# A change to a kernel

A Trainium2 kernel in raw Bass. Each change is traced through the code before it is run; then its result is given, and at the end why.

## The inputs

From the reference program:

~~~python
kernel_name = 'mk_adaln_d1_jaxref_r4_3fa73c'
~~~

The reference program's inputs, by name, type and shape:

~~~text
L0_attn_h_t: float32 [4, 1024, 256]
L0_attn_W_DQ: float32 [256, 32]
L0_attn_b_DQ: float32 [32]
L0_attn_W_UQ: float32 [32, 1024]
L0_attn_b_UQ: float32 [1024]
L0_attn_W_DKV: float32 [256, 32]
L0_attn_b_DKV: float32 [32]
L0_attn_W_UK: float32 [32, 1024]
L0_attn_b_UK: float32 [1024]
L0_attn_W_UV: float32 [32, 1024]
L0_attn_b_UV: float32 [1024]
L0_attn_W_QR: float32 [32, 256]
L0_attn_b_QR: float32 [256]
L0_attn_W_KR: float32 [256, 32]
L0_attn_b_KR: float32 [32]
L0_attn_W_O: float32 [1024, 256]
L0_attn_b_O: float32 [256]
L0_ffn_router_w: float32 [8, 256]
L0_ffn_w1: float32 [8, 256, 1024]
L0_ffn_b1: float32 [8, 1024]
L0_ffn_w2: float32 [8, 1024, 256]
L0_ffn_b2: float32 [8, 256]
L0_c: float32 [4, 256]
L0_wmod: float32 [256, 1536]
~~~

## The kernel

This version passes the check below. Parts that the changes do not touch are left out, as marked.

~~~python
from contextlib import ExitStack
import numpy as np
import concourse.bass as bass
from concourse import mybir
fp32 = mybir.dt.float32
fp16 = mybir.dt.float16
bf16 = mybir.dt.bfloat16
i32 = mybir.dt.int32
u32 = mybir.dt.uint32
ALU = mybir.AluOpType
ACT = mybir.ActivationFunctionType
AX = mybir.AxisListType
P = 128
B, S, D = 4, 1024, 256
H, DK, DC, DR = 8, 128, 32, 32
E, F = 8, 1024
N = B * S
CAP = -(-3 * N // (2 * E))
KD = D // P
ST = S // P
NT = N // P
SLOTS = E * CAP
ET = CAP // P
FT = F // P
HALF = 512
LR = DC + DR
QROWS = 3 * DC + 2
SCALE = float(DK + DR) ** -0.5
# ... lines 29 to 42 stand in the diff
    kept_gates = nc.dram_tensor("kept_gates", [B, 4 * D], fp32).ap()
    ctx = ExitStack()
    with ctx:
        def sem(name):
            return ctx.enter_context(nc.semaphore(name))
        def sb(scope, name, shape, dt=fp32):
            return scope.enter_context(nc.sbuf_tensor(name, shape, dt))
        def ps(scope, name, shape, dt=fp32):
            return scope.enter_context(nc.psum_tensor(name, shape, dt))
        ident = sb(ctx, "ident", [P, P])
        ident16 = sb(ctx, "ident16", [P, P], fp16)
        upto16 = sb(ctx, "upto16", [P, P], fp16)
        ones16 = sb(ctx, "ones16", [P, P], fp16)
        mod = sb(ctx, "mod", [P, B, 4, D])
        GA, SB_, CB, GB = range(4)
        proj = sb(ctx, "proj", [P, KD, D])
        attn_bias = sb(ctx, "attn_bias", [P, D])
        cols = sb(ctx, "cols", [P, 96])
        b1T = cols[:, 0:64].rearrange("p (e f) -> p e f", e=E)
        rwT = cols[:, 64:80].rearrange("p (e k) -> p k e", e=E)
        rev = sb(ctx, "rev", [P, E])
# ... lines 64 to 72 stand in the diff
            eng.wait_ge(const_v, 1)
            for sm, value in waits:
                eng.wait_ge(sm, value)
        inner = ExitStack()
        KA = sb(inner, "KA", [P, N], fp16)
        CQ = sb(inner, "CQ", [QROWS + 1, 2, N], fp16)
        KX = sb(inner, "KX", [QROWS + 1, KRING, S], fp16)
        VV = sb(inner, "VV", [P, NT, VP], fp16)
        V32 = sb(inner, "V32", [P, NT, DC + 1])
# ... lines 82 to 85 left out
        projb = latents.enter_context(nc.sbuf_tensor("projb", [P, B, KD, D], fp32, side="right"))
        one = ExitStack()
        GROUP = 4
        NG = NT // GROUP
        xs = x1
        wk = sb(one, "wk", [P, KD, P])
        wq = sb(one, "wq", [P, KD, 3 * DC])
        bk = sb(one, "bk", [P, 1])
        bq = sb(one, "bq", [3 * DC, 1])
        uq = sb(one, "uq", [QROWS, H * DK])
        qr = sb(one, "qr", [QROWS, H, DR])
        ukv = sb(one, "ukv", [2 * DC, H * DK])
        rows = sb(one, "rows", [96, P])
# ... lines 99 to 105 stand in the diff
        shift_row = sb(one, "shift_row", [B, 2 * D])
        gate_row = sb(one, "gate_row", [B, 4, D])
        shiftT = sb(one, "shiftT", [P, 4, B])
# ... lines 109 to 115 stand in the diff
        rstd = sb(one, "rstd", [P, NT])
        nmr = sb(one, "nmr", [P, NT])
        xn = sb(one, "xn", [P, 4, GROUP, D])
        hT = sb(one, "hT", [P, 2, KD, S])
        sign = sb(one, "sign", [B, 2, D])
        size = sb(one, "size", [B, 2, D])
        gbias = sb(one, "gbias", [P, D])
        t_ps = [ps(one, f"t_ps{n}", [P, HALF]) for n in range(3)]
# ... lines 124 to 132 left out
        const_p = sem("const_p")
# ... lines 134 to 158 left out
        SHIFT, COLUMNS, GATES, UQ, UKV, PROJ, BIAS, FOLD, SIDE = 0, 1, 2, 4, 6, 7, 9, 10, 12
        GATE_STEPS = 5
        with nc.Block() as block:
            @block.sync
            def _(sp):
# ... lines 164 to 186 left out
                    load_x(g)
                sp.wait_ge(gate_steps, GATE_STEPS)
                sp.dma_start(kept_gates, gate_row[:].rearrange("b m d -> b (m d)")).then_inc(gates_kept, 16)
# ... lines 190 to 200 stand in the diff
                    ac.dma_start(dst, src).then_inc(sm, 16)
                load(rows[80:88, :], c.rearrange("b (k p) -> (b k) p", p=P), rows_in)
                load(rows[88:96, :], b_UV.rearrange("(h d) -> h d", d=DK), rows_in)
# ... lines 204 to 255 left out
            def _(pool):
                nc.gpsimd.memset(ident[:], 0.0).then_inc(const_p, 1)
                nc.gpsimd.memset(ident16[:], 0.0).then_inc(const_p, 1)
                nc.gpsimd.memset(upto16[:], 1.0).then_inc(const_p, 1)
                pool.wait_ge(const_p, 3)
                for m in (ident, ident16):
                    nc.gpsimd.affine_select(out=m[:], in_=m[:], compare_op=ALU.not_equal, fill=1.0, base=0,
                                            pattern=[[-1, P]], channel_multiplier=1).then_inc(const_p, 1)
                nc.gpsimd.affine_select(out=upto16[:], in_=upto16[:], compare_op=ALU.is_ge, fill=0.0, base=0,
                                        pattern=[[1, P]], channel_multiplier=-1).then_inc(const_p, 1)
# ... lines 266 to 271 stand in the diff
                def power(g):
# ... lines 273 to 303 stand in the diff
                        nc.vector.bn_stats(stats[:, n, :], xs[:, n, :]).then_inc(ln_v, 1)
                    v.wait_ge(ln_v, g * (2 * GROUP) + GROUP)
                    for n in range(GROUP * g, GROUP * (g + 1)):
                        nc.vector.bn_aggr(mv[:, n, :], stats[:, n, :]).then_inc(ln_v, 1)
                    v.wait_ge(ln_v, (g + 1) * (2 * GROUP))
                    at = slice(g * GROUP, (g + 1) * GROUP)
                    nc.vector.tensor_scalar(vare[:, at], mv[:, at, 1], EPS, None, ALU.add).then_inc(ln_var, 1)
                def shift_of(g):
                    at = slice(g * GROUP, (g + 1) * GROUP)
                    v.wait_ge(ln_rstd, g + 1)
                    nc.vector.scalar_tensor_tensor(nmr[:, at], mv[:, at, 0], -1.0, rstd[:, at], ALU.mult, ALU.mult).then_inc(ln_shift, 1)
                def side_out(n):
                    v.wait_ge(side_ready, n + 1)
                    bank = t_ps[2]
                    if n == SHIFT:
                        nc.vector.tensor_copy(shift_row[:], bank[0:B, :]).then_inc(side_done, 1)
                    elif n == COLUMNS:
                        nc.vector.tensor_copy(shiftT[:, 0:2, :], bank[:, 0:2 * B].rearrange("p (m b) -> p m b", b=B)).then_inc(shift_done, 1)
# ... lines 322 to 354 left out
                def keys_low(b):
                    at = slice(b * S, (b + 1) * S)
# ... lines 357 to 359 left out
                def queries_low(b):
                    at = slice(b * S, (b + 1) * S)
# ... lines 362 to 364 left out
                def take_values(b):
                    v.wait_ge(v_ready, b + 1)
                    tiles = slice(b * ST, (b + 1) * ST)
# ... lines 368 to 406 left out
                nc.vector.tensor_copy(bvrep[:], cols[:, 88:96].unsqueeze(2).broadcast_to([P, H, P])).then_inc(cols_done, 1)
# ... lines 408 to 412 left out
                take_values(0)
                spread(6)
                v.wait_ge(const_p, 9)
# ... lines 416 to 421 stand in the diff
                side_out(PROJ)
                side_out(PROJ + 1)
                shift_of(7)
# ... lines 425 to 440 left out
            def _(te):
                mm = nc.tensor.matmul
                def turn(g):
                    te.wait_ge(ln_xn, GROUP * g + GROUP)
                    for k in range(KD):
# ... lines 446 to 449 left out
                        for t in range(GROUP):
                            last = nc.tensor.transpose(t_ps[k][:, t * P:(t + 1) * P],
                                                       xn[:, g % 4, t, k * P:(k + 1) * P], ident[:])
                        last.then_inc(xT_ready, 1)
                def latent(b, which):
# ... lines 455 to 459 left out
                    for g in range(2):
                        if which == 0:
                            te.wait_ge(hT_ready, 4 * b + 2 * g + 2)
                        for k in range(KD):
                            last = mm(o[0:m, g * HALF:(g + 1) * HALF], w[:, k, :], hT[:, b % 2, k, g * HALF:(g + 1) * HALF],
                                      start=k == 0, stop=k == KD - 1)
                    last.then_inc(kq_ready, 1)
                def values(b):
# ... lines 468 to 470 left out
                    for t in range(ST):
                        last = nc.tensor.transpose(v_ps[:, t, :], KA[:, b * S + t * P:b * S + (t + 1) * P], ident16[:])
                    last.then_inc(v_ready, 1)
                def side(n):
# ... lines 475 to 483 left out
                    if n == COLUMNS:
                        for m in range(4):
                            last = nc.tensor.transpose(bank[:, m * B:(m + 1) * B], shift_row[:, m * P:(m + 1) * P], ident[0:B, 0:B])
                    elif n < UQ:
                        c = 0 if n == SHIFT else n - GATES + 1
                        for k in range(KD):
                            last = mm(bank[0:B, :], silc[:, :, k], wm[:, k, c * HALF:(c + 1) * HALF], start=k == 0, stop=k == KD - 1)
                    elif n < UKV:
                        for h in range(4):
                            last = nc.tensor.transpose(bank[:, h * P:h * P + QROWS], uq[:, (4 * (n - UQ) + h) * DK:(4 * (n - UQ) + h + 1) * DK],
                                                       ident[0:QROWS, 0:QROWS])
                    elif n == UKV:
                        for h in range(H):
                            last = nc.tensor.transpose(bank[:, h * 2 * DC:(h + 1) * 2 * DC], ukv[:, h * DK:(h + 1) * DK],
                                                       ident[0:2 * DC, 0:2 * DC])
                    elif n >= FOLD:
                        for i in range(4):
                            h = 4 * (n - FOLD) + i
                            at = slice(i * P, i * P + QROWS)
                            for r in (0, LR):
                                mm(bank[r:r + DC, at], ukvT[:, h, 0:DC], uqT[:, h, 0:QROWS], start=True, stop=True)
                                last = mm(bank[r + DC:r + LR, at], qr[:, h, :], ident[0:QROWS, 0:QROWS], start=True, stop=True)
# ... lines 506 to 553 left out
        o_n = latents.enter_context(nc.sbuf_tensor("o_n", [P, NT, D], fp32, side="right"))
# ... lines 555 to 599 left out
        with nc.Block() as block:
# ... lines 601 to 718 left out
            def _(v):
# ... lines 720 to 730 left out
                def keys_low(n, f):
                    v.wait_ge(kh_done, 2 * n + f + 1)
                    at = KX[LR:QROWS - 1, n % KRING, f * HALF:(f + 1) * HALF]
# ... lines 734 to 753 left out
        four = ExitStack()
# ... lines 755 to 759 left out
        w2l = sb(four, "w2l", [P, 2, FT, D], fp16)
# ... lines 761 to 764 left out
        w1_high = sem("w1_high")
        w2_high = sem("w2_high")
        w1_low = sem("w1_low")
# ... lines 768 to 777 stand in the diff
        mv3 = sb(three, "mv3", [P, NT, 2])
        var3 = sb(three, "var3", [P, NT])
        rstd3 = sb(three, "rstd3", [P, NT])
        top = sb(three, "top", [P, ST])
        below = sb(three, "below", [P, ST, E])
        ex = sb(three, "ex", [P, ST, E])
        ranked = sb(three, "ranked", [P, ST, E])
        best = sb(three, "best", [P, ST])
        onehot = sb(three, "onehot", [P, ST, E], fp16)
        seen = sb(three, "seen", [P, E])
        earlier = sb(three, "earlier", [P, E], fp16)
        picked = sb(three, "picked", [P, ST, E])
        pos = sb(three, "pos", [P, ST])
        start_of = sb(three, "start_of", [P, ST])
        kept = sb(three, "kept", [P, ST])
# ... lines 793 to 803 stand in the diff
        x1_done = sem("x1_done")
        stat3 = sem("stat3")
        mean3 = sem("mean3")
# ... lines 807 to 809 left out
        divided = sem("divided")
        modulated = sem("modulated")
        turned = sem("turned")
        turned_out = sem("turned_out")
        logits = sem("logits")
# ... lines 815 to 848 stand in the diff
                sp.dma_start(w2f[:], w2_e[1]).then_inc(w2_in, 16)
            @block.scalar
            def _(ac):
                def stage_heads(n):
                    ac.wait_ge(o_turned, n + 1)
                    if n >= 2:
                        ac.wait_ge(projected, n - 1)
                    nc.scalar.activation(stage[:, n % 2, :, :], oT_ps[n % 2][:], ACT.Copy).then_inc(staged, 1)
# ... lines 857 to 863 stand in the diff
                        ac.wait_ge(logits, n - 1)
                    nc.scalar.activation(hsT[:, n % 2, :, :], tr_ps[n % 2][:], ACT.Copy).then_inc(turned_out, 1)
                def exponentials(b):
                    ac.wait_ge(route, b * NROUTE + R_BELOW)
                    if b:
                        ac.wait_ge(route, (b - 1) * NROUTE + R_TOTAL)
                    nc.scalar.activation(ex[:], below[:], ACT.Exp).then_inc(exps3, 1)
                def weight(n):
                    b = n // ST
                    ac.wait_ge(route, b * NROUTE + R_GATE)
                    if b >= 2:
                        ac.wait_ge(gates_out[b % 2], 16)
                    nc.scalar.activation(gb_row[:, b % 2, n % ST, :], mod[:, b, GB, :], ACT.Copy,
                                         scale=gate_of[:, n:n + 1]).then_inc(weighted, 1)
                stage_heads(0)
                for g, j, n in rounds():
                    if n + 1 < NT:
                        stage_heads(n + 1)
                    if 0 <= n - TURN_LAG - 1 < NT:
                        take_turned(n - TURN_LAG - 1)
                    if 0 <= n - SCALE_LAG < NT:
# ... lines 885 to 893 stand in the diff
                ac.wait_ge(w2_in, 16)
                nc.scalar.activation(w2h[:, 0], w2f[:], ACT.Copy).then_inc(w2_high, 1)
            @block.gpsimd
            def _(pool):
                def power(g):
                    at = slice(g * GROUP, (g + 1) * GROUP)
                    pool.wait_ge(var3_done, g + 1)
# ... lines 901 to 929 stand in the diff
                def residual(n):
                    v.wait_ge(projected, n + 1)
                    V.tensor_tensor(x1[:, n, :], a_ps[n % 2][:, 0:D], x1[:, n, :], ALU.add).then_inc(x1_done, 1)
                def spread(n):
                    v.wait_ge(x1_done, n + 1)
                    V.bn_stats(st3[:, n, :], x1[:, n, :]).then_inc(stat3, 1)
                def moments(n):
                    v.wait_ge(stat3, n + 1)
                    V.bn_aggr(mv3[:, n, :], st3[:, n, :]).then_inc(mean3, 1)
                def variances(g):
                    at = slice(g * GROUP, (g + 1) * GROUP)
                    v.wait_ge(mean3, (g + 1) * GROUP)
# ... lines 942 to 948 stand in the diff
                rev_w = rev[:].unsqueeze(1).broadcast_to([P, ST, E])
                first_w = first_slot[:].unsqueeze(1).broadcast_to([P, ST, E])
                def choose(b):
                    lg_ps = lp_ps[b % 2][:, 0, :, :]
                    at = b * NROUTE
                    v.wait_ge(logits, (b + 1) * ST)
                    V.tensor_reduce(top[:], lg_ps, AX.X, ALU.max).then_inc(route, 1)
                    if b:
                        v.wait_ge(exps3, b)
                    v.wait_ge(route, at + 1)
                    V.tensor_tensor(below[:], lg_ps, wide(top[:]), ALU.subtract).then_inc(route, 1)
                    v.wait_ge(route, at + 2)
                    V.scalar_tensor_tensor(ranked[:], below[:], 0.0, rev_w, ALU.is_equal, ALU.mult).then_inc(route, 1)
                    v.wait_ge(route, at + 3)
                    V.tensor_reduce(best[:], ranked[:], AX.X, ALU.max).then_inc(route, 1)
# ... lines 964 to 971 left out
                def place(b):
                    at = b * NROUTE + 7
                    tiles = slice(b * ST, (b + 1) * ST)
                    v.wait_ge(pos_ready, b + 1)
                    V.tensor_tensor(picked[:], lp_ps[b % 2][:, 1, :, :], onehot[:], ALU.mult).then_inc(route, 1)
                    V.tensor_reduce(seen[:], onehot[:].rearrange("p t e -> p e t"), AX.X, ALU.add).then_inc(route, 1)
                    v.wait_ge(route, at + 1)
                    V.tensor_reduce(pos[:], picked[:], AX.X, ALU.add).then_inc(route, 1)
                    v.wait_ge(route, at + 2)
                    if b:
                        V.tensor_tensor(earlier[:], earlier[:], seen[:], ALU.add).then_inc(route, 1)
                    else:
                        V.tensor_copy(earlier[:], seen[:]).then_inc(route, 1)
                    v.wait_ge(route, at + 3)
                    V.tensor_scalar(kept[:], pos[:], float(CAP), None, ALU.is_le).then_inc(route, 1)
                    V.tensor_tensor(slot_f[:], pos[:], start_of[:], ALU.add).then_inc(route, 1)
                    v.wait_ge(exps3, b + 1)
                    V.tensor_reduce(total[:], ex[:], AX.X, ALU.add).then_inc(route, 1)
                    v.wait_ge(route, at + 6)
                    V.scalar_tensor_tensor(moved[:], slot_f[:], trash[:], kept[:], ALU.subtract, ALU.mult).then_inc(route, 1)
# ... lines 992 to 998 stand in the diff
                    if 0 < n <= NT:
                        moments(n - 1)
# ... lines 1001 to 1003 left out
                    if n < NT:
                        spread(n)
                    if j == 1 and routed_at(g) is not None:
# ... lines 1007 to 1012 stand in the diff
                V.tensor_tensor(w2l[:, 0], w2f[:], w2h[:, 0], ALU.subtract).then_inc(w2_low, 1)
            @block.tensor
            def _(te):
                mm = nc.tensor.matmul
                def turn_heads(n):
                    if n >= 2:
                        te.wait_ge(staged, n - 1)
                    for k in range(KD):
                        last = nc.tensor.transpose(oT_ps[n % 2][:, k, :], o_n[:, n, k * P:(k + 1) * P], ident[:])
                    last.then_inc(o_turned, 1)
                def project(n):
# ... lines 1024 to 1026 left out
                    for a in range(KD):
                        last = mm(a_ps[n % 2][:, 0:D], stage[:, n % 2, a, :], projb[:, n // ST, a, :], start=a == 0, stop=a == KD - 1)
                    last.then_inc(projected, 1)
                def turn(n):
                    te.wait_ge(modulated, n + 1)
# ... lines 1032 to 1044 stand in the diff
                def positions(b):
                    te.wait_ge(route, b * NROUTE + R_ONEHOT)
                    pos_ps = lp_ps[b % 2][:, 1, :, :]
                    flat = pos_ps.rearrange("p t e -> p (t e)")
                    mm(flat, upto16[:], onehot[:].rearrange("p t e -> p (t e)"), start=True, stop=False)
                    if b:
                        mm(pos_ps, ones16[:], earlier[:].unsqueeze(1).broadcast_to([P, ST, E]), start=False, stop=False)
                    for t in range(ST - 1):
# ... lines 1053 to 1058 stand in the diff
                    if n + 2 < NT:
                        turn_heads(n + 2)
                    if n < NT:
                        project(n)
                    if 0 <= n - TURN_LAG - 2 < NT:
                        route_logits(n - TURN_LAG - 2)
                    if 0 <= n - TURN_LAG < NT:
# ... lines 1066 to 1076 stand in the diff
        act_h = sb(four, "act_h", [P, FT, CAP], fp16)
        act_l = sb(four, "act_l", [P, FT, CAP], fp16)
        tb = sb(four, "tb", [P, ET, 2 * D])
        yo = sb(four, "yo", [P, ET, D])
        NW = CAP // 2
        TURNS = KD * ET // 4
        xt_ps = [ps(four, f"xt_ps{n}", [P, HALF]) for n in range(2)]
# ... lines 1084 to 1090 stand in the diff
        up_ready = sem("up_ready")
        gelu_done = sem("gelu_done")
        act_high = sem("act_high")
        act_low = sem("act_low")
        y_ready = sem("y_ready")
        y_based = sem("y_based")
        y_gated = sem("y_gated")
        y_whole = sem("y_whole")
# ... lines 1099 to 1138 stand in the diff
                    nc.gpsimd.indirect_dma_start(
                        out=tb[:, s, :], out_offset=None, in_=tbuf,
                        in_offset=bass.IndirectOffsetOnAxis(ap=who(e, s), axis=0),
                        bounds_check=N - 1, oob_is_err=False).then_inc(gathered, 16)
                def send(e, s):
                    pool.wait_ge(y_whole, ET * e + s + 1)
                    nc.gpsimd.indirect_dma_start(
                        out=out_rows, out_offset=bass.IndirectOffsetOnAxis(ap=who(e, s), axis=0),
                        in_=yo[:, s, :], in_offset=None,
                        bounds_check=N - 1, oob_is_err=False).then_inc(returned[s], 16)
                nc.gpsimd.memset(tb[:], 0.0).then_inc(tb_clear, 1)
                pool.wait_ge(tb_clear, 1)
                pool.wait_ge(tokens_out, 16 * 2 * B)
# ... lines 1152 to 1160 stand in the diff
            def _(ac):
                def rows_high(e, r):
                    ac.wait_ge(xt_ready, TURNS * e + r + 1)
                    nc.scalar.activation(xh[:, e % 2, r * HALF:(r + 1) * HALF], xt_ps[(TURNS * e + r) % 2][:],
                                         ACT.Copy).then_inc(xh_done, 1)
# ... lines 1166 to 1173 left out
                def high(e, f):
                    i = FT * e + f
                    if e:
                        ac.wait_ge(y_ready, ET * e)
                    ac.wait_ge(gelu_done, i + 1)
                    nc.scalar.activation(act_h[:, f, :], act_f[:, i % 3, :], ACT.Copy).then_inc(act_high, 1)
                def up_weights_high(e):
                    ac.wait_ge(w1_in, 16 * (e + 1))
                    nc.scalar.activation(w1h[:, e % 2], w1f[:], ACT.Copy).then_inc(w1_high, 1)
                def down_weights_high(e):
                    ac.wait_ge(w2_in, 16 * (e + 1))
                    nc.scalar.activation(w2h[:, e % 2], w2f[:], ACT.Copy).then_inc(w2_high, 1)
                for r in range(TURNS):
                    rows_high(0, r)
                for e in range(E):
                    gelu(e, 0)
                    for f in range(1, FT):
                        gelu(e, f)
                        high(e, f - 1)
                        if e == 0 and f == 4:
                            up_weights_high(1)
                    high(e, FT - 1)
                    if e + 1 < E:
                        for r in range(TURNS):
# ... lines 1198 to 1202 left out
            def _(v):
                V = nc.vector
                def rows_low(e, r):
                    at = slice(r * HALF, (r + 1) * HALF)
                    v.wait_ge(xh_done, TURNS * e + r + 1)
# ... lines 1208 to 1219 left out
                def base(e, s):
# ... lines 1221 to 1226 left out
                    V.tensor_tensor(yo[:, s, :], y_ps[s % 2][:, 0:D], b2w[:, e % 2, :], ALU.add).then_inc(y_based, 1)
                def gate(e, s):
                    i = ET * e + s
                    if s == 0:
                        v.wait_ge(gathered, 16 * ET * (e + 1))
                    v.wait_ge(y_based, i + 1)
                    V.tensor_tensor(yo[:, s, :], yo[:, s, :], tb[:, s, D:2 * D], ALU.mult).then_inc(y_gated, 1)
                def whole(e, s):
                    i = ET * e + s
                    v.wait_ge(y_gated, i + 1)
                    V.tensor_tensor(yo[:, s, :], yo[:, s, :], tb[:, s, 0:D], ALU.add).then_inc(y_whole, 1)
                for r in range(TURNS):
                    rows_low(0, r)
                for e in range(E):
                    for f in range(FT):
                        low(e, f)
                        if f == (1 if e else 4) and e + 1 < E:
                            up_weights_low(e + 1)
                    if e + 1 < E:
                        rows_low(e + 1, 0)
                        rows_low(e + 1, 1)
                    for s in range(ET):
                        base(e, s)
# ... lines 1250 to 1254 left out
                        whole(e, s)
            @block.tensor
            def _(te):
# ... lines 1258 to 1270 stand in the diff
                    if f == 0:
                        te.wait_ge(xl_done, TURNS * (e + 1))
                        te.wait_ge(w1_low, e + 1)
                    if i >= 2:
                        te.wait_ge(gelu_done, i - 1)
                    for w, x, c in ((w1h, xh, 0), (w1h, xl, 1), (w1l, xh, 2)):
                        for k in range(KD):
                            for n in range(2):
                                last = mm(g_ps4[i % 2][:, n, 0:NW], w[:, u, k, f * P:(f + 1) * P],
                                          x[:, u, k * CAP + n * NW:k * CAP + (n + 1) * NW],
                                          start=c == 0 and k == 0, stop=c == 2 and k == KD - 1)
                    last.then_inc(up_ready, 1)
                def down(e, s):
# ... lines 1284 to 1288 left out
                    for f in range(FT):
                        if s == 0:
                            te.wait_ge(act_low, FT * e + f + 1)
                        for x, w, c in ((act_h, w2h, 0), (act_h, w2l, 1), (act_l, w2h, 2)):
                            last = mm(y_ps[s % 2][:, 0:D], x[:, f, s * P:(s + 1) * P], w[:, u, f, :],
# ... lines 1294 to 1325 left out
~~~

## The check

Each version is built for the chip and then run in the instruction-level simulator with its race detector on. The run must end, and the outputs must be finite and agree with the reference within bounds. A version can fail by a data race, a semaphore race, a deadlock, NaN or inf, wrong values, a read of memory that it has not written, or a refusal by the build. The simulator fills memory that was never written with NaN and refuses most reads of bytes that still belong to an earlier tile.

## Change 1, to the kernel above

~~~diff
--- before.py
+++ after.py
@@ -29,14 +29,14 @@
 EPS = 1e-5
 VC = 2 * DC + 1
 VP = 2 * DC + 2
-ROW = D + 4
-NOBODY = 1 << 20
+BLOCKS = E * ET
 KRING = 4
 def adaln_block(nc, h_t, W_DQ, b_DQ, W_UQ, b_UQ, W_DKV, b_DKV, W_UK, b_UK, W_UV, b_UV, W_QR, b_QR,
                 W_KR, b_KR, W_O, b_O, router_w, w1, b1, w2, b2, c, wmod, out):
     x_tiles = h_t.rearrange("b (t p) d -> p (b t) d", p=P)
     out_tiles = out.rearrange("b (t p) d -> p (b t) d", p=P)
-    xbuf = nc.dram_tensor("xbuf", [SLOTS + P, ROW], fp32).ap()
+    token_rows = nc.dram_tensor("token_rows", [N, D], fp32).ap()
+    token_tiles = token_rows.rearrange("(t p) d -> p t d", p=P)
     tbuf = nc.dram_tensor("tbuf", [N, 2 * D], fp32).ap()
     tbuf_tiles = tbuf.rearrange("(t p) d -> p t d", p=P)
     out_rows = out.rearrange("b s d -> (b s) d")
@@ -64,9 +64,11 @@
         first_slot = sb(ctx, "first_slot", [P, E])
         trash = sb(ctx, "trash", [P, 1])
         minus_half = sb(ctx, "minus_half", [P, ST])
+        lane_of = sb(ctx, "lane_of", [P, P])
+        block_of = sb(ctx, "block_of", [P, BLOCKS])
+        token_parts = sb(ctx, "token_parts", [P, 2, NT], i32)
         x1 = sb(ctx, "x1", [P, NT, D])
         gate_of = sb(ctx, "gate_of", [P, NT])
-        zeroed = sem("zeroed")
         const_v = sem("const_v")
         def wait_apart(eng, *waits):
             waits = [(sm, value if isinstance(value, int) else eng.compute_val(value)) for sm, value in waits]
@@ -99,7 +101,7 @@
         wo = sb(one, "wo", [DK, H, D])
         bo = sb(one, "bo", [1, D])
         wm = sb(one, "wm", [P, KD, 6 * D])
-        iota_i = sb(one, "iota_i", [P, 2 * E + 1], i32)
+        iota_i = sb(one, "iota_i", [P, 2 * E + 1 + P + BLOCKS], i32)
         silc = sb(one, "silc", [P, B, KD])
         bvrep = sb(one, "bvrep", [P, H, P])
         onesrow = sb(one, "onesrow", [1, P])
@@ -109,7 +111,6 @@
         uqT = sb(one, "uqT", [P, H, P])
         ukvT = sb(one, "ukvT", [P, H, 2 * DC])
         G = sb(one, "G", [P, H, QROWS])
-        zeros = sb(one, "zeros", [P, 7, ROW])
         stats = sb(one, "stats", [P, NT, 6])
         mv = sb(one, "mv", [P, NT, 2])
         vare = sb(one, "vare", [P, NT])
@@ -190,11 +191,6 @@
                 sp.wait_ge(gates_kept, 16)
                 sp.dma_start(mod[:].rearrange("p b m d -> p (b m d)"),
                              kept_gates.rearrange("(a b) n -> a (b n)", a=1).broadcast_to([P, B * 4 * D])).then_inc(mod_in, 16)
-                sp.wait_ge(const_v, 3)
-                for n in range((SLOTS + P) // (7 * P)):
-                    sp.dma_start(xbuf[n * 7 * P:(n + 1) * 7 * P, :].rearrange("(p r) d -> p (r d)", p=P),
-                                 zeros[:].rearrange("p r d -> p (r d)")).then_inc(zeroed, 16)
-                sp.wait_ge(zeroed, 16 * ((SLOTS + P) // (7 * P)))
             @block.scalar
             def _(ac):
                 def load(dst, src, sm):
@@ -266,6 +262,11 @@
                 nc.gpsimd.iota(iota_i[:, 0:E], pattern=[[-1, E]], base=E, channel_multiplier=0).then_inc(const_p, 1)
                 nc.gpsimd.iota(iota_i[:, E:2 * E], pattern=[[CAP, E]], base=-1, channel_multiplier=0).then_inc(const_p, 1)
                 nc.gpsimd.iota(iota_i[:, 2 * E:2 * E + 1], pattern=[[0, 1]], base=SLOTS, channel_multiplier=1).then_inc(const_p, 1)
+                nc.gpsimd.iota(iota_i[:, 2 * E + 1:2 * E + 1 + P], pattern=[[1, P]], base=0, channel_multiplier=0).then_inc(const_p, 1)
+                nc.gpsimd.iota(iota_i[:, 2 * E + 1 + P:2 * E + 1 + P + BLOCKS], pattern=[[1, BLOCKS]], base=0,
+                               channel_multiplier=0).then_inc(const_p, 1)
+                nc.gpsimd.iota(token_parts[:, 0, :], pattern=[[P, NT]], base=-N, channel_multiplier=0).then_inc(const_p, 1)
+                nc.gpsimd.iota(token_parts[:, 1, :], pattern=[[0, NT]], base=0, channel_multiplier=1).then_inc(const_p, 1)
                 def fill(n, dst, value):
                     pool.wait_ge(const_p, n)
                     nc.gpsimd.memset(dst, value).then_inc(const_p, 1)
@@ -273,31 +274,28 @@
                     at = slice(g * GROUP, (g + 1) * GROUP)
                     pool.wait_ge(ln_var, g + 1)
                     nc.gpsimd.tensor_tensor(rstd[:, at], vare[:, at], minus_half[:, 0:GROUP], ALU.pow).then_inc(ln_rstd, 1)
-                fill(9, ones16[:], 1.0)
-                fill(10, onesrow[:], 1.0)
-                fill(11, VV[:, :, 2 * DC:VP], 1.0)
-                pool.wait_ge(const_p, 12)
+                fill(13, ones16[:], 1.0)
+                fill(14, onesrow[:], 1.0)
+                fill(15, VV[:, :, 2 * DC:VP], 1.0)
+                pool.wait_ge(const_p, 16)
                 pool.wait_ge(const_v, 1)
                 power(0)
                 pool.wait_ge(ln_rstd, 1)
-                fill(12, KX[3 * DC:QROWS + 1, :, :], -1.0)
-                pool.wait_ge(const_p, 13)
+                fill(16, KX[3 * DC:QROWS + 1, :, :], -1.0)
+                pool.wait_ge(const_p, 17)
                 power(1)
                 pool.wait_ge(ln_rstd, 2)
-                fill(13, CQ[3 * DC:QROWS, 0, :], 1.0)
-                pool.wait_ge(const_p, 14)
+                fill(17, CQ[3 * DC:QROWS, 0, :], 1.0)
+                pool.wait_ge(const_p, 18)
                 power(2)
                 pool.wait_ge(ln_rstd, 3)
-                fill(14, V32[:, :, DC:DC + 1], 1.0)
-                pool.wait_ge(const_p, 15)
+                fill(18, V32[:, :, DC:DC + 1], 1.0)
+                pool.wait_ge(const_p, 19)
                 for g in range(3, NG):
                     power(g)
             @block.vector
             def _(v):
                 nc.vector.memset(minus_half[:], -0.5).then_inc(const_v, 1)
-                nc.vector.memset(zeros[:], 0.0).then_inc(const_v, 1)
-                v.wait_ge(const_v, 2)
-                nc.vector.memset(zeros[:].bitcast(i32)[:, :, D:D + 1], NOBODY).then_inc(const_v, 1)
                 def spread(g):
                     v.wait_ge(x_in[g], 16)
                     for n in range(GROUP * g, GROUP * (g + 1)):
@@ -416,6 +414,8 @@
                 nc.vector.tensor_copy(rev[:], iota_i[:, 0:E])
                 nc.vector.tensor_copy(first_slot[:], iota_i[:, E:2 * E])
                 nc.vector.tensor_copy(trash[:], iota_i[:, 2 * E:2 * E + 1])
+                nc.vector.tensor_copy(lane_of[:], iota_i[:, 2 * E + 1:2 * E + 1 + P])
+                nc.vector.tensor_copy(block_of[:], iota_i[:, 2 * E + 1 + P:2 * E + 1 + P + BLOCKS])
                 shift_of(6)
                 keys_low(1)
                 spread(7)
@@ -768,10 +768,23 @@
         w2_low = sem("w2_low")
         tokens_out = sem("tokens_out")
         gates_out = [sem(f"gates_out{n}") for n in range(2)]
-        scattered = sem("scattered")
+        rows_out = sem("rows_out")
+        collected = sem("collected")
+        xb_clear = sem("xb_clear")
+        xb_in = [sem(f"xb_in{n}") for n in range(ET)]
+        xb = sb(four, "xb", [P, ET, D])
+        slot_token = sb(four, "slot_token", [P, BLOCKS], u32)
+        def who(e, s):
+            return slot_token[:, e * ET + s:e * ET + s + 1]
+        def rows_of(e, s):
+            nc.gpsimd.indirect_dma_start(
+                out=xb[:, s, :], out_offset=None, in_=token_rows,
+                in_offset=bass.IndirectOffsetOnAxis(ap=who(e, s), axis=0),
+                bounds_check=N - 1, oob_is_err=False).then_inc(xb_in[s], 16)
+        HS = 3 * ST
         three = ExitStack()
         stage = sb(three, "stage", [P, 2, KD, P])
-        hs = sb(three, "hs", [P, NT, ROW])
+        hs = sb(three, "hs", [P, HS, D])
         gb_row = sb(three, "gb_row", [P, 2, ST, D])
         hsT = sb(three, "hsT", [P, 2, KD, P])
         st3 = sb(three, "st3", [P, NT, 6])
@@ -793,11 +806,17 @@
         slot_f = sb(three, "slot_f", [P, ST])
         moved = sb(three, "moved", [P, ST])
         total = sb(three, "total", [P, ST])
-        to_slot = sb(three, "to_slot", [P, NT], u32)
+        to_slot = sb(three, "to_slot", [P, ST], i32)
+        block_at = sb(three, "block_at", [P, ST], i32)
+        lane_at = sb(three, "lane_at", [P, ST])
+        block_hot = sb(three, "block_hot", [P, ST, BLOCKS], fp16)
+        token_hot = sb(three, "token_hot", [P, 2, ST, BLOCKS], fp16)
+        lane_hot = sb(three, "lane_hot", [P, ST, P], fp16)
         oT_ps = [ps(three, f"oT_ps{n}", [P, KD, P]) for n in range(2)]
         a_ps = [ps(three, f"a_ps{n}", [P, HALF]) for n in range(2)]
         tr_ps = [ps(three, f"tr_ps{n}", [P, KD, P]) for n in range(2)]
-        lp_ps = [ps(three, f"lp_ps{n}", [P, 2, ST, E]) for n in range(2)]
+        lp_ps = [ps(three, f"lp_ps{n}", [P, 3, ST, E]) for n in range(2)]
+        table_f = sb(three, "table_f", [P, 2, BLOCKS])
         o_turned = sem("o_turned")
         staged = sem("staged")
         projected = sem("projected")
@@ -815,34 +834,41 @@
         exps3 = sem("exps3")
         route = sem("route")
         pos_ready = sem("pos_ready")
-        numbered = sem("numbered")
+        lanes_done = sem("lanes_done")
+        tabled = sem("tabled")
         weighted = sem("weighted")
-        NROUTE = 17
-        R_BELOW, R_ONEHOT, R_TOTAL, R_GATE, R_SLOTS = 2, 5, 14, 16, 17
+        NROUTE = 21
+        R_BELOW, R_ONEHOT, R_TOTAL, R_GATE, R_LANES, R_TOKENS = 2, 5, 14, 16, 19, 21
         GROUP = 4
         NG = NT // GROUP
-        SCALE_LAG, TURN_LAG, SCATTER_LAG = 6, 8, 20
+        SCALE_LAG, TURN_LAG, WEIGHT_LAG = 6, 8, 20
         def rounds():
             for g in range(NG + 3):
                 for j in range(GROUP):
                     yield g, j, GROUP * g + j
         def routed_at(g):
             return g // 2 - 2 if g % 2 == 0 and g >= 4 else None
+        def tabled_at(g):
+            return g // 2 - 2 if g % 2 == 1 and g >= 5 else None
         with nc.Block() as block:
             @block.sync
             def _(sp):
                 sp.dma_start(w1f[:], w1_e[0]).then_inc(w1_in, 16)
                 sp.dma_start(w2f[:], w2_e[0]).then_inc(w2_in, 16)
+                def gates(b):
+                    sp.wait_ge(weighted, (b + 1) * ST)
+                    sp.dma_start(tbuf_tiles[:, b * ST:(b + 1) * ST, D:2 * D], gb_row[:, b % 2, :, :]).then_inc(gates_out[b % 2], 16)
                 for b in range(B):
                     tiles = slice(b * ST, (b + 1) * ST)
                     sp.wait_ge(x1_done, (b + 1) * ST)
                     sp.dma_start(out_tiles[:, tiles, :], x1[:, tiles, :]).then_inc(tokens_out, 16)
                     sp.dma_start(tbuf_tiles[:, tiles, 0:D], x1[:, tiles, :]).then_inc(tokens_out, 16)
-                    if b:
-                        sp.wait_ge(weighted, b * ST)
-                        sp.dma_start(tbuf_tiles[:, (b - 1) * ST:b * ST, D:2 * D], gb_row[:, (b - 1) % 2, :, :]).then_inc(gates_out[(b - 1) % 2], 16)
-                sp.wait_ge(weighted, B * ST)
-                sp.dma_start(tbuf_tiles[:, (B - 1) * ST:B * ST, D:2 * D], gb_row[:, (B - 1) % 2, :, :]).then_inc(gates_out[(B - 1) % 2], 16)
+                    if b >= 2:
+                        gates(b - 2)
+                    sp.wait_ge(modulated, (b + 1) * ST)
+                    sp.dma_start(token_tiles[:, tiles, :], hs[:, b * ST % HS:b * ST % HS + ST, :]).then_inc(rows_out, 16)
+                for b in range(B - 2, B):
+                    gates(b)
                 sp.wait_ge(w1_low, 1)
                 sp.dma_start(w1f[:], w1_e[1]).then_inc(w1_in, 16)
                 sp.wait_ge(w2_low, 1)
@@ -857,7 +883,7 @@
                 def divide(n):
                     ac.wait_ge(rstd3_done, n // GROUP + 1)
                     ac.wait_ge(centred, n + 1)
-                    nc.scalar.activation(hs[:, n, 0:D], hs[:, n, 0:D], ACT.Copy, scale=rstd3[:, n:n + 1]).then_inc(divided, 1)
+                    nc.scalar.activation(hs[:, n % HS, :], hs[:, n % HS, :], ACT.Copy, scale=rstd3[:, n:n + 1]).then_inc(divided, 1)
                 def take_turned(n):
                     ac.wait_ge(turned, n + 1)
                     if n >= 2:
@@ -885,9 +911,9 @@
                         divide(n - SCALE_LAG)
                     if j == 1 and routed_at(g) is not None:
                         exponentials(routed_at(g))
-                    if n - SCATTER_LAG >= 0:
-                        weight(n - SCATTER_LAG)
-                for n in range(NT + 3 * GROUP - SCATTER_LAG, NT):
+                    if n - WEIGHT_LAG >= 0:
+                        weight(n - WEIGHT_LAG)
+                for n in range(NT + 3 * GROUP - WEIGHT_LAG, NT):
                     weight(n)
                 ac.wait_ge(w1_in, 16)
                 nc.scalar.activation(w1h[:, 0], w1f[:], ACT.Copy).then_inc(w1_high, 1)
@@ -901,29 +927,27 @@
                     nc.gpsimd.tensor_tensor(rstd3[:, at], var3[:, at], minus_half[:, 0:GROUP], ALU.pow).then_inc(rstd3_done, 1)
                 def modulate(n):
                     pool.wait_ge(divided, n + 1)
-                    nc.gpsimd.tensor_tensor(hs[:, n, 0:D], hs[:, n, 0:D], mod[:, n // ST, SB_, :], ALU.add).then_inc(modulated, 1)
-                def scatter(n):
-                    if n == 0:
-                        pool.wait_ge(numbered, 2)
-                        pool.wait_ge(zeroed, 16 * ((SLOTS + P) // (7 * P)))
-                    if n % ST == 0:
-                        pool.wait_ge(route, n // ST * NROUTE + R_SLOTS)
-                        pool.wait_ge(modulated, n + ST)
-                    nc.gpsimd.indirect_dma_start(
-                        out=xbuf, out_offset=bass.IndirectOffsetOnAxis(ap=to_slot[:, n:n + 1], axis=0),
-                        in_=hs[:, n, :], in_offset=None).then_inc(scattered, 16)
-                nc.gpsimd.memset(hs[:, :, D:ROW], 0.0).then_inc(numbered, 1)
-                pool.wait_ge(numbered, 1)
-                nc.gpsimd.iota(hs[:].bitcast(i32)[:, :, D], pattern=[[P, NT]], base=0, channel_multiplier=1).then_inc(numbered, 1)
+                    nc.gpsimd.tensor_tensor(hs[:, n % HS, :], hs[:, n % HS, :], mod[:, n // ST, SB_, :], ALU.add).then_inc(modulated, 1)
+                def lanes(b):
+                    pool.wait_ge(route, b * NROUTE + R_LANES)
+                    if b:
+                        pool.wait_ge(tabled, b)
+                    nc.gpsimd.tensor_tensor(lane_hot[:], lane_of[:].unsqueeze(1).broadcast_to([P, ST, P]),
+                                            lane_at[:].unsqueeze(2).broadcast_to([P, ST, P]), ALU.is_equal).then_inc(lanes_done, 1)
+                nc.gpsimd.memset(xb[:], 0.0).then_inc(xb_clear, 1)
                 for g, j, n in rounds():
                     if j == 0 and 0 < g <= NG:
                         power(g - 1)
+                    if j == 0 and tabled_at(g) is not None:
+                        lanes(tabled_at(g))
                     if 0 <= n - SCALE_LAG < NT:
                         modulate(n - SCALE_LAG)
-                    if 0 <= n - SCATTER_LAG:
-                        scatter(n - SCATTER_LAG)
-                for n in range(NT + 3 * GROUP - SCATTER_LAG, NT):
-                    scatter(n)
+                lanes(B - 1)
+                pool.wait_ge(xb_clear, 1)
+                pool.wait_ge(rows_out, 16 * B)
+                pool.wait_ge(collected, B)
+                for s in range(ET):
+                    rows_of(0, s)
             @block.vector
             def _(v):
                 V = nc.vector
@@ -942,7 +966,9 @@
                     V.tensor_scalar(var3[:, at], mv3[:, at, 1], EPS, None, ALU.add).then_inc(var3_done, 1)
                 def centre(n):
                     v.wait_ge(mean3, n + 1)
-                    V.scalar_tensor_tensor(hs[:, n, 0:D], x1[:, n, :], mv3[:, n, 0:1], mod[:, n // ST, CB, :],
+                    if n == HS:
+                        v.wait_ge(rows_out, 16)
+                    V.scalar_tensor_tensor(hs[:, n % HS, :], x1[:, n, :], mv3[:, n, 0:1], mod[:, n // ST, CB, :],
                                            ALU.subtract, ALU.mult).then_inc(centred, 1)
                 def wide(ap):
                     return ap.unsqueeze(2).broadcast_to([P, ST, E])
@@ -992,7 +1018,29 @@
                     v.wait_ge(route, at + 7)
                     V.reciprocal(gate_of[:, tiles], total[:]).then_inc(route, 1)
                     v.wait_ge(route, at + 8)
-                    V.tensor_scalar(to_slot[:, tiles], moved[:], trash[:], None, ALU.add).then_inc(route, 1)
+                    V.tensor_scalar(to_slot[:], moved[:], trash[:], None, ALU.add).then_inc(route, 1)
+                    v.wait_ge(route, at + 10)
+                    V.tensor_single_scalar(block_at[:], to_slot[:], 7, ALU.logical_shift_right).then_inc(route, 1)
+                    v.wait_ge(route, at + 11)
+                    if b:
+                        v.wait_ge(lanes_done, b)
+                    V.scalar_tensor_tensor(lane_at[:], block_at[:], -float(P), to_slot[:], ALU.mult, ALU.add).then_inc(route, 1)
+                    if b:
+                        v.wait_ge(tabled, b)
+                    V.tensor_tensor(block_hot[:], block_of[:].unsqueeze(1).broadcast_to([P, ST, BLOCKS]),
+                                    block_at[:].unsqueeze(2).broadcast_to([P, ST, BLOCKS]), ALU.is_equal).then_inc(route, 1)
+                    v.wait_ge(route, at + 13)
+                    V.tensor_tensor(token_hot[:], block_hot[:].unsqueeze(1).broadcast_to([P, 2, ST, BLOCKS]),
+                                    token_parts[:, :, tiles].unsqueeze(3).broadcast_to([P, 2, ST, BLOCKS]), ALU.mult).then_inc(route, 1)
+                def collect(b):
+                    found = lp_ps[b % 2][:, 2, :, :].rearrange("p t e -> p (t e)")[:, 0:BLOCKS]
+                    v.wait_ge(tabled, b + 1)
+                    if b == 0:
+                        V.tensor_scalar(table_f[:, 0, :], found, float(N), None, ALU.add).then_inc(collected, 1)
+                    else:
+                        v.wait_ge(collected, b)
+                        to = table_f[:, b % 2, :] if b < B - 1 else slot_token[:]
+                        V.tensor_tensor(to, found, table_f[:, (b - 1) % 2, :], ALU.add).then_inc(collected, 1)
                 for g, j, n in rounds():
                     if n < NT:
                         residual(n)
@@ -1007,6 +1055,9 @@
                         choose(routed_at(g))
                     if j == 3 and routed_at(g) is not None:
                         place(routed_at(g))
+                    if j == 3 and tabled_at(g) is not None:
+                        collect(tabled_at(g))
+                collect(B - 1)
                 v.wait_ge(w1_high, 1)
                 V.tensor_tensor(w1l[:, 0], w1f[:], w1h[:, 0], ALU.subtract).then_inc(w1_low, 1)
                 v.wait_ge(w2_high, 1)
@@ -1032,13 +1083,14 @@
                     if n >= 2:
                         te.wait_ge(turned_out, n - 1)
                     for k in range(KD):
-                        last = nc.tensor.transpose(tr_ps[n % 2][:, k, :], hs[:, n, k * P:(k + 1) * P], ident[:])
+                        last = nc.tensor.transpose(tr_ps[n % 2][:, k, :], hs[:, n % HS, k * P:(k + 1) * P], ident[:])
                     last.then_inc(turned, 1)
                 def route_logits(n):
                     b, t = n // ST, n % ST
                     te.wait_ge(turned_out, n + 1)
                     if t == 0 and b >= 2:
                         te.wait_ge(route, (b - 1) * NROUTE)
+                        te.wait_ge(collected, b - 1)
                     for k in range(KD):
                         last = mm(lp_ps[b % 2][:, 0, t, :], hsT[:, n % 2, k, :], rwT[:, k, :], start=k == 0, stop=k == KD - 1)
                     last.then_inc(logits, 1)
@@ -1053,6 +1105,15 @@
                         last = mm(pos_ps[:, t + 1:ST, :], ones16[:], onehot[:, t, :].unsqueeze(1).broadcast_to([P, ST - 1 - t, E]),
                                   start=False, stop=t == ST - 2)
                     last.then_inc(pos_ready, 1)
+                def table(b):
+                    te.wait_ge(route, b * NROUTE + R_TOKENS)
+                    te.wait_ge(lanes_done, b + 1)
+                    found = lp_ps[b % 2][:, 2, :, :].rearrange("p t e -> p (t e)")[:, 0:BLOCKS]
+                    for t in range(ST):
+                        for part in range(2):
+                            last = mm(found, lane_hot[:, t, :], token_hot[:, part, t, :],
+                                      start=t == 0 and part == 0, stop=t == ST - 1 and part == 1)
+                    last.then_inc(tabled, 1)
                 turn_heads(0)
                 turn_heads(1)
                 for g, j, n in rounds():
@@ -1066,11 +1127,12 @@
                         turn(n - TURN_LAG)
                     if j == 2 and routed_at(g) is not None:
                         positions(routed_at(g))
+                    if j == 2 and tabled_at(g) is not None:
+                        table(tabled_at(g))
+                table(B - 1)
         three.close()
         latents.close()
-        XB = 3
         b2w = sb(four, "b2w", [P, 2, D])
-        xb = sb(four, "xb", [P, XB, ET, ROW])
         xh = sb(four, "xh", [P, 2, KD * CAP], fp16)
         xl = sb(four, "xl", [P, 2, KD * CAP], fp16)
         act_f = sb(four, "act_f", [P, 3, CAP])
@@ -1084,7 +1146,6 @@
         g_ps4 = [ps(four, f"g_ps{n}", [P, 2, HALF]) for n in range(2)]
         y_ps = [ps(four, f"y_ps{n}", [P, HALF]) for n in range(2)]
         b2_in = [sem(f"b2_in{n}") for n in range(2)]
-        xb_in = [sem(f"xb_in{n}") for n in range(XB)]
         xt_ready = sem("xt_ready")
         xh_done = sem("xh_done")
         xl_done = sem("xl_done")
@@ -1099,40 +1160,25 @@
         gathered = sem("gathered")
         returned = [sem(f"returned{s}") for s in range(ET)]
         tb_clear = sem("tb_clear")
-        xb_e = xbuf[0:SLOTS, :].rearrange("(e s p) d -> e p s d", p=P, s=ET)
         with nc.Block() as block:
             @block.sync
             def _(sp):
-                def rows_of(e):
-                    if e >= XB:
-                        sp.wait_ge(xt_ready, TURNS * (e - XB + 1))
-                        for s in range(ET):
-                            sp.wait_ge(returned[s], 16 * (e - XB + 1))
-                    sp.dma_start(xb[:, e % XB, :, :], xb_e[e]).then_inc(xb_in[e % XB], 16)
                 def offset_of(e):
                     if e >= 2:
                         sp.wait_ge(y_based, ET * (e - 1))
                     sp.dma_start(b2w[:, e % 2, :], b2[e:e + 1, :].broadcast_to([P, D])).then_inc(b2_in[e % 2], 16)
-                sp.wait_ge(scattered, 16 * NT)
-                rows_of(0)
                 offset_of(0)
-                rows_of(1)
                 offset_of(1)
-                rows_of(2)
                 for e in range(2, E):
                     sp.wait_ge(w1_low, e)
                     sp.dma_start(w1f[:], w1_e[e]).then_inc(w1_in, 16)
                     sp.wait_ge(w2_low, e)
                     sp.dma_start(w2f[:], w2_e[e]).then_inc(w2_in, 16)
                     offset_of(e)
-                    if e + 1 < E:
-                        rows_of(e + 1)
                 for s in range(ET):
                     sp.wait_ge(returned[s], 16 * E)
             @block.gpsimd
             def _(pool):
-                def who(e, s):
-                    return xb[:, e % XB, s, D:D + 1].bitcast(u32)
                 def fetch(e, s):
                     if e:
                         pool.wait_ge(y_whole, ET * (e - 1) + s + 1)
@@ -1152,9 +1198,12 @@
                 for n in range(2):
                     pool.wait_ge(gates_out[n], 16 * B // 2)
                 for e in range(E):
-                    pool.wait_ge(xb_in[e % XB], 16 * (e // XB + 1))
                     for s in range(ET):
                         fetch(e, s)
+                    if e + 1 < E:
+                        pool.wait_ge(xt_ready, TURNS * (e + 1))
+                        for s in range(ET):
+                            rows_of(e + 1, s)
                     for s in range(ET):
                         send(e, s)
             @block.scalar
@@ -1258,13 +1307,14 @@
                 mm = nc.tensor.matmul
                 def turn(e, r):
                     i = TURNS * e + r
-                    te.wait_ge(xb_in[e % XB], 16 * (e // XB + 1))
+                    for s in ((0, 1, 2, 3), (4, 5), ())[r]:
+                        te.wait_ge(xb_in[s], 16 * (e + 1))
                     if i >= 2:
                         te.wait_ge(xl_done, i - 1)
                     for n in range(4 * r, 4 * r + 4):
                         k, s = n // ET, n % ET
                         last = nc.tensor.transpose(xt_ps[i % 2][:, (n % 4) * P:(n % 4 + 1) * P],
-                                                   xb[:, e % XB, s, k * P:(k + 1) * P], ident[:])
+                                                   xb[:, s, k * P:(k + 1) * P], ident[:])
                     last.then_inc(xt_ready, 1)
                 def up(e, f):
                     u, i = e % 2, FT * e + f
~~~

### Trace

1. Hunks in order.
- Header and DRAM: `BLOCKS = E * ET` added, `xbuf` replaced by `token_rows` [N, D].
- Constants: `lane_of`, `block_of`, `token_parts` added, `zeroed` removed, `iota_i` widened, `zeros` and its fills gone, four iotas added, `fill` numbers raised by 4, two V copies added.
- Phase three memory: `rows_out`, `collected`, `xb_clear`, `xb_in[6]`, `xb`, `slot_token`, one-hot buffers, `table_f`. `hs` shrinks to 24 slots and `lp_ps` gets a third plane.
- Counts and loops: `NROUTE` 21, new sp store loop, `lanes`, `table`, `collect`, `rows_of`, `centre` wait at `n == HS`.
- Phase four: `xb` single-buffered, gathers on gpsimd, per-`s` waits in `turn`.

2. Constants. CAP = 768, ET = 6, BLOCKS = 48, SLOTS = 6144, HS = 24, TURNS = 3. Pool increments `const_p` by three memsets, three selects and seven iotas, so 13. `fill(13)`, `fill(14)`, `fill(15)` take it to 16, which matches `pool.wait_ge(const_p, 16)`. Later fills give 17, 18, 19.

3. Does V read the new iota columns too early? It does `v.wait_ge(const_p, 9)`, yet the lane and block columns come with increments 10 and 11. Before that stands `take_values(0)` with `v.wait_ge(v_ready, 1)`. Those values derive from normalised tokens needing `rstd`, and `power(0)` is issued only after `const_p` 16. The intermediate lines are partly left out, but the printed chain orders the iotas before the copies. Any other `const_p` waits in left-out lines cannot be judged.

4. Arithmetic of the table. For a kept token `to_slot` = slot, `block_at` = slot >> 7, and `lane_at` = slot - 128*block. A dropped token has 6144 + p, block 48, outside 0..47, so its row is all zero. `token_parts` holds 128t - 4096 and p. In fp16 the first is a multiple of 128 no larger than 4096 in size, and the second is below 128, so both are exact. The sum over the two parts is token - 4096. `collect(0)` adds 4096 once, so an empty slot gives 4096, beyond `bounds_check=N - 1`, and is skipped. `xb` is cleared first, so skipped rows hold finite data. Values are right.

5. Route counts. In `place`, at = 21b + 7: picked 1, seen 2, pos 3, earlier 4, kept 5, slot_f 6, total 7, moved 8, reciprocal 9, to_slot 10, block_at 11, lane_at 12, block_hot 13, token_hot 14. So R_LANES = 19 and R_TOKENS = 21 hold, and each reader waits for its producer (`at + 10`, `at + 11`, `at + 13`). Reuse of `lane_at` is covered by `lanes_done` b, and that of `token_hot` and `lane_hot` by `tabled` b.

6. Operand legality. `lanes` on gpsimd touches SBUF only. `collect` has one PSUM input and one SBUF input. `found` is 48 fp32 columns in a 768-byte tile, inside one bank; oT, a, tr and lp make eight banks. `token_hot` uses three free dims, within the three-dimensional form. The shift gives int32 from int32 with an immediate 7. No refusal is visible. `hs` falls from 33280 to 24576 bytes, while `xb` adds 6144, the one-hots 4352 and small tables under 1 KiB, so growth is small and the total cannot be formed.

7. PSUM bank sharing. `table(b)` waits for R_TOKENS, after V's last read of logits and positions for b. Its start flag clears bits in the bank, but the earlier groups there are finished. `route_logits` for b + 2 waits for route 21(b + 1) and `collected` b + 1, so V has finished reading `found`. No open group is interleaved and no read collides.

8. Deadlock of the new waits. Take b = 0: `place(0)` at n = 19, `lanes(0)` at n = 20, `table(0)` at n = 22, `collect(0)` at n = 23, and `route_logits(16)` at n = 26. For b = 2 these are n = 35, 36, 38, 39. The last, b = 3, has `place` at g = 10, and lanes, table and collect follow the loop. Each producer precedes its consumer with no return edge. `gates(0)` runs in sp's b = 2 trip, before weights of batch 2 wait on it.

9. Ring reuse of `hs`. `centre(24)` writes slot 0, where tile 0 stood. PE's `turn(0..7)` has finished, since `choose(0)` waited for logits 8 earlier on V. Another reader is sp's DMA: `sp.dma_start(token_tiles[:, tiles, :], hs[...]).then_inc(rows_out, 16)`. V guards with `if n == HS: v.wait_ge(rows_out, 16)`.

10. Can only batch 0's store meet that 16? sp runs b = 0: wait modulated 8, store, up to +16. Then b = 1: `x1_done` 16, token stores, `modulated` 16, and a second store on the same `rows_out`. Nothing in this trip waits for `rows_out` 16. `modulated` 16 comes from `modulate(15)`, Pool round n = 21. It does not need `centre(24)`, which cannot precede round 24, as it reads `x1[:, 24]`. So both stores can be in flight as V waits.

11. Does queue order rescue it? Both stores are from sp. The Trainium skill's page "DMA: Bandwidth & Descriptors" says completion is not FIFO per issuing engine, and that when two DMAs in flight share a semaphore, early engine completions of the later one can fill the earlier one's count. So 16 may be, say, 10 from store 0 and 6 from store 1, while engines of store 0 still read slots 0..7. V would overwrite them. The wait can be met by different increments.

12. Is there another ordering? `gates_out[b % 2]` splits its semaphore by parity, and its next increment follows the wait through `weighted`. `rows_out` has neither. No other V wait before `centre(24)` depends on store 0's completion. The final Pool wait `rows_out, 16 * B` is a full total and is sound. The fault stands.

13. Phase four. `xb_in[s]` gets 16 per expert, and the next gather waits for `xt_ready` 3(e + 1), so those counts do not mix. r = 0 reads s 0..3, r = 1 reads 4, 5, 0, 1, r = 2 reads 2..5, all covered. `who` is now the persistent `slot_token`, written before `collected` 4.

14. Weighing. The table arithmetic, counts, banks and ring writes hold. The intermediate wait on `rows_out` does not: the second store is issued without order to it on every schedule, and the related memory race on `hs` follows from the same wait. The detector is expected to report the semaphore first. The remaining doubts are whether the detector treats same-queue DMA increments as ordered, and the left-out `const_p` waits.

Verdict before the run: it fails with a semaphore race (chance of passing: 20 in 100).

### Result

The version was refused by the build.

~~~text
AssertionError: tensor_tensor on nc.gpsimd: is_equal with in0 dt.float32, in1 dt.float32 and out dt.float16 has no Pool-engine datapath: with a floating-point out the Pool engine runs only pow, or add, subtract and mult on floating-point inputs (neuron-cc: NCC_IBIR766 "the Pool engine only supports pow/add/subtract/mult for float TensorTensor", or NCC_IXCG966 / NCC_IXCG083 when in0 is a 32- or 64-bit integer); use nc.vector.tensor_tensor
  line 1373, in kernel: adaln_block(nc, *args, result)
  line 922, in adaln_block: @block.gpsimd
  line 942, in _: lanes(tabled_at(g))
  line 935, in lanes: nc.gpsimd.tensor_tensor(lane_hot[:], lane_of[:].unsqueeze(1).broadcast_to([P, ST, P]),
~~~

## Trying a fix

The message says that `nc.gpsimd.tensor_tensor` has no datapath for `is_equal` with two fp32 inputs and an fp16 output: with a floating-point output Pool runs only pow, add, subtract and mult. Change 1 wrote this in `lanes`, where `lane_of` and `lane_at` are fp32 and `lane_hot` is fp16. Step 6 checked only that `lanes` stays in SBUF. The other printed Pool `tensor_tensor` calls use pow or add. A repair can build the same one-hot on an engine whose `tensor_tensor` compares; Vector already builds `block_hot` so, and writes `lane_at`. The waits on `R_LANES` and `tabled` and the count `lanes_done` must stay. Steps 10 and 11 also hold: stores 0 and 1 share `rows_out` unordered before `centre(24)` waits for 16, so each later store must wait for the earlier ones.

~~~diff
--- before.py
+++ after.py
@@ -867,4 +867,6 @@
                         gates(b - 2)
                     sp.wait_ge(modulated, (b + 1) * ST)
+                    if b:
+                        sp.wait_ge(rows_out, 16 * b)
                     sp.dma_start(token_tiles[:, tiles, :], hs[:, b * ST % HS:b * ST % HS + ST, :]).then_inc(rows_out, 16)
                 for b in range(B - 2, B):
@@ -929,19 +931,10 @@
                     pool.wait_ge(divided, n + 1)
                     nc.gpsimd.tensor_tensor(hs[:, n % HS, :], hs[:, n % HS, :], mod[:, n // ST, SB_, :], ALU.add).then_inc(modulated, 1)
-                def lanes(b):
-                    pool.wait_ge(route, b * NROUTE + R_LANES)
-                    if b:
-                        pool.wait_ge(tabled, b)
-                    nc.gpsimd.tensor_tensor(lane_hot[:], lane_of[:].unsqueeze(1).broadcast_to([P, ST, P]),
-                                            lane_at[:].unsqueeze(2).broadcast_to([P, ST, P]), ALU.is_equal).then_inc(lanes_done, 1)
                 nc.gpsimd.memset(xb[:], 0.0).then_inc(xb_clear, 1)
                 for g, j, n in rounds():
                     if j == 0 and 0 < g <= NG:
                         power(g - 1)
-                    if j == 0 and tabled_at(g) is not None:
-                        lanes(tabled_at(g))
                     if 0 <= n - SCALE_LAG < NT:
                         modulate(n - SCALE_LAG)
-                lanes(B - 1)
                 pool.wait_ge(xb_clear, 1)
                 pool.wait_ge(rows_out, 16 * B)
@@ -1033,4 +1026,10 @@
                     V.tensor_tensor(token_hot[:], block_hot[:].unsqueeze(1).broadcast_to([P, 2, ST, BLOCKS]),
                                     token_parts[:, :, tiles].unsqueeze(3).broadcast_to([P, 2, ST, BLOCKS]), ALU.mult).then_inc(route, 1)
+                def lanes(b):
+                    v.wait_ge(route, b * NROUTE + R_LANES)
+                    if b:
+                        v.wait_ge(tabled, b)
+                    V.tensor_tensor(lane_hot[:], lane_of[:].unsqueeze(1).broadcast_to([P, ST, P]),
+                                    lane_at[:].unsqueeze(2).broadcast_to([P, ST, P]), ALU.is_equal).then_inc(lanes_done, 1)
                 def collect(b):
                     found = lp_ps[b % 2][:, 2, :, :].rearrange("p t e -> p (t e)")[:, 0:BLOCKS]
@@ -1056,6 +1055,9 @@
                     if j == 3 and routed_at(g) is not None:
                         place(routed_at(g))
+                    if j == 0 and tabled_at(g) is not None:
+                        lanes(tabled_at(g))
                     if j == 3 and tabled_at(g) is not None:
                         collect(tabled_at(g))
+                lanes(B - 1)
                 collect(B - 1)
                 v.wait_ge(w1_high, 1)
~~~

Vector compares into fp16 for `block_hot`, so `lane_hot` should build there. `lanes(b)` follows `place(b)` and precedes `collect(b)` on Vector, and needs only the earlier `tabled`, so no cycle arises. The new sp wait orders store 1 after the 16 counted increments. What remains is what the refusal hid: integer operands in the shift and in `lane_at`, the space total, and left-out waits on `const_p`. A pass is likelier than not. Chance of passing: 69 in 100.

The patched version failed with a data race.

~~~text
RaceCondition: Single-core race (core 0)
WRITE(act_l) without proper synchronization with prior op READ(gb_row) that updates gates_out1 to 32, but this WRITE only waited on gates_out1 >= 16. The prior op is SDMA packets on HWDGE queue of SP (qSPDynamicHW) engines 0,1,2,3,4,5,6,7,8,9,10,11,12,13,14,15 (#77 on engine 0).
Prior Instruction I-10976 :  SP DMACopy wait:S[weighted]>=32 out=[dt.float32@tbuf_set+1573120:[[512, 128], [65536, 8], [1, 256]]] in=[dt.float32@gb_row_set+2048:[[4096, 128], [256, 8], [1, 256]]] queue=qSPDynamicHW mode=Copy oob_is_err=True cce_op=AluOpType.bypass single_packet=False ant_dge_precooked=True  update:S[gates_out1]+=16
[cut]
~~~

### A second try, on top of the first

The first fault is gone; the build accepts `lanes` on Vector, and one that it hid shows. The READ is sp's `gates(3)`: `weighted` 32 and element offset 2048 of `gb_row` mark batch 3 in slot 1. It takes `gates_out[1]` to 32. Only `weight(24)` had waited for that count, at 16. After `three.close()`, `act_l` lies over those bytes, and Vector writes it in phase four. Before change 1, sp loaded `xb` after the gate stores on the same queue: within a ring a later packet's write follows an earlier packet's read, so `xb_in` covered the stores. The change moved these loads to gpsimd gathers, of which those for expert 0 wait for `rows_out` but not for `gates_out`. A repair must finish both gate stores before the memory is reused. At sp's block end one wait pair serves every later tile, `act_h` included. The message is cut after the prior instruction.

~~~diff
--- before.py
+++ after.py
@@ -876,4 +876,6 @@
                 sp.wait_ge(w2_low, 1)
                 sp.dma_start(w2f[:], w2_e[1]).then_inc(w2_in, 16)
+                for n in range(2):
+                    sp.wait_ge(gates_out[n], 16 * B // 2)
             @block.scalar
             def _(ac):
~~~

Each parity gets two stores of 16, so 32 is the full total and no increment can stand in for another. Both stores are issued earlier on sp, so the wait adds no cycle. It closes the fault if the block's end joins the engines. The `hs` stores are covered by Pool's `rows_out` wait. Another lost queue ordering in left-out lines, or wrong values, remains possible. Chance of passing: 80 in 100.

The patched version passed the check.

The pass confirms that Vector builds `lane_hot` and that the `gates_out` waits close the second fault; the patched version was not run on a chip. It cures the build's refusal and the race. No run tested the `rows_out` wait alone. That wait also keeps all four row stores apart, which the fault of steps 10 to 12 does not need; the wait at `b == 1` would do. "Only `weight(24)`" is false: `weight(24)` to `weight(31)` wait for 16, and Pool waits for 32 before its fetches, which does not order the reported write of Vector. "Must stay" and "must wait" are false: a `route` increment or separate semaphores would serve.

## Why change 1 failed

The deciding rule comes from the message: with a floating-point out, the Pool engine's `tensor_tensor` runs only `pow`, or `add`, `subtract` and `mult` on floating-point inputs. A comparison is outside it, whatever the waits around it. Before the change no such comparison was issued on Pool.

The second fault follows another rule. A new tile may be written over an old one only once every DMA that reads the old one is known to have finished that read, through a wait or another order. Within one ring a later packet's write comes after an earlier packet's read. The old row loads of `xb` were issued by sp behind the gate stores, and Tensor waited for them before it turned rows, so the phase-four writes that follow the turned rows needed no wait on `gates_out`. The gathers issued by `nc.gpsimd` carry no such order, since they run on another queue and this order holds only within one ring. The wait of sp for 32 on both `gates_out` supplies it at the block's end.

On a chip. The build refuses this version, so no program exists and nothing reaches a chip.

The trace in hindsight. Step 6 went wrong. It closed `lanes` with "`lanes` on gpsimd touches SBUF only" and "No refusal is visible". It tested memory space and assumed that any ALU op runs on Pool, although the op and the dtypes were printed; the rule itself stands only in the message. Its "small tables under 1 KiB" is also too low: `lane_of`, `block_of`, `token_parts`, `slot_token` and `table_f` alone take 512 + 192 + 256 + 192 + 384 = 1536 bytes per partition. That did not bear on the result.

The counts in steps 2, 5 and 8 recount correctly. Step 14 ranked the semaphore race first, but a refusal by the build precedes any run.

The fault of steps 10 to 12 is supported by the printed lines: nothing orders the second store's increments after V's wait or after all of the first store's increments. No run shows it, since the first try already mended it.

Step 13 checked the counts of the gathers, but not what the sp row loads had ordered by their queue. The run of the first try showed that loss as a race on `gb_row`, which the trace had not foreseen.

To carry over. When a change adds a `tensor_tensor` on `nc.gpsimd`, check the ALU op together with the input and output dtypes, besides the memory space. With a floating-point out, this call refuses a comparison such as `is_equal`, which `nc.vector.tensor_tensor` takes. When a change moves a DMA to another queue, look for earlier DMAs of the old queue whose reads it had ordered, and see that a wait or another order still puts those reads before the reuse of their memory.
